# A change to a kernel

A Trainium2 kernel in raw Bass for eight cores. Each change is traced through the code before it is run; then its result is given, and at the end why.

## The inputs

From the reference program:

~~~python
kernel_name = 'mk_seq_postln_d1_jaxref_1024_0634b2'
def setup_inputs(seed: int = 0):
    np.random.seed(seed)
    _w = jnp.asarray
    def _L0_attn_setup():
        import jax, jax.numpy as jnp
        import numpy as np
        B, S, E, H, D = (2, 2048, 1024, 16, 64)
        key = jax.random.key(seed)
        ks = jax.random.split(key, 9)
        sc = 0.02
        return {'x': jax.random.normal(ks[0], (B, S, E), dtype=jnp.float32), 'Wq': jax.random.normal(ks[1], (H, E, D), dtype=jnp.float32) * sc, 'bq': jax.random.normal(ks[2], (H, D), dtype=jnp.float32) * sc, 'Wk': jax.random.normal(ks[3], (H, E, D), dtype=jnp.float32) * sc, 'bk': jax.random.normal(ks[4], (H, D), dtype=jnp.float32) * sc, 'Wv': jax.random.normal(ks[5], (H, E, D), dtype=jnp.float32) * sc, 'bv': jax.random.normal(ks[6], (H, D), dtype=jnp.float32) * sc, 'Wo': jax.random.normal(ks[7], (E, E), dtype=jnp.float32) * sc, 'bo': jax.random.normal(ks[8], (E,), dtype=jnp.float32) * sc}
    _L0_attn_in = _L0_attn_setup()
    def _L0_ffn_setup():
        import jax, jax.numpy as jnp
        import numpy as np
        DIM = 1024
        HIDDEN = 3072
        SCALE = 1.0 / 127.0
        def _dequant(w_int, dtype):
            return w_int.astype(dtype) * jnp.asarray(SCALE, dtype)
        key = jax.random.key(seed)
        k_x, k_g, k_u, k_d = jax.random.split(key, 4)
        x = jax.random.normal(k_x, (4, 2048, DIM), dtype=jnp.float32)
        w_gate = jax.random.randint(k_g, (HIDDEN, DIM), -127, 128, dtype=jnp.int32)
        w_up = jax.random.randint(k_u, (HIDDEN, DIM), -127, 128, dtype=jnp.int32)
        w_down = jax.random.randint(k_d, (DIM, HIDDEN), -127, 128, dtype=jnp.int32)
        return {'x': x, 'w_gate': w_gate, 'w_up': w_up, 'w_down': w_down}
    _L0_ffn_in = _L0_ffn_setup()
    _d = {
        "L0_attn_x": _L0_attn_in["x"],
        "L0_attn_Wq": _L0_attn_in["Wq"],
        "L0_attn_bq": _L0_attn_in["bq"],
        "L0_attn_Wk": _L0_attn_in["Wk"],
        "L0_attn_bk": _L0_attn_in["bk"],
        "L0_attn_Wv": _L0_attn_in["Wv"],
        "L0_attn_bv": _L0_attn_in["bv"],
        "L0_attn_Wo": _L0_attn_in["Wo"],
        "L0_attn_bo": _L0_attn_in["bo"],
        "L0_ffn_w_gate": _L0_ffn_in["w_gate"],
        "L0_ffn_w_up": _L0_ffn_in["w_up"],
        "L0_ffn_w_down": _L0_ffn_in["w_down"],
    }
    _x0 = _d["L0_attn_x"]
    _d["L0_attn_x"] = jax.random.normal(jax.random.fold_in(jax.random.key(seed), 1), (4, 4096, 1024), dtype=_x0.dtype)
    del _x0
    return _d
~~~

## The kernel

This version passes the check below. Parts that the changes do not touch are left out, as marked.

~~~python
import itertools
import numpy as np
import ml_dtypes
from contextlib import ExitStack
import concourse.bass as bass
import concourse.mybir as mybir
from concourse.bass_utils import run_bass_kernel_spmd
F32 = mybir.dt.float32
BF16 = mybir.dt.bfloat16
I32 = mybir.dt.int32
AF = mybir.ActivationFunctionType
ALU = mybir.AluOpType
SEQ, EMB, NHEAD, DHEAD, HID = 4096, 1024, 16, 64, 3072
NPAIR, NEC, NHC = 8, 8, 24
NTC = SEQ // 128
NQ = 2176
SCALE = 0.125
FS2 = 1.0 / (127.0 * 127.0)
EPS = 1e-5
NSLOT = 11
STEP = 2
LAG = 16
PROJECTED = 7
NROWS = 7
NOUT = 4
SBUF0 = 16512
KB = 1024
class Role:
    def __init__(self, rows, sets, parts, ny2):
        self.rows = rows
        self.n = sum(b - a for a, b in rows)
        self.keys = max(b for _, b in rows)
        self.chunks = self.keys // 128
        self.xblocks = [(k, min(512, self.keys - k)) for k in range(0, self.keys, 512)]
        self.blocks = []
        self.spans = []
        q0 = 0
        for a, b in rows:
            self.blocks += [(q0 + r - a, min(256, b - r), r // 128) for r in range(a, b, 256)]
            for a1, b1 in ((a, min(b, 1024)), (max(a, 1024), b)):
                self.spans += [(q0 + r - a, min(512, b1 - r)) for r in range(a1, b1, 512)]
            q0 += b - a
        self.sets = sets
        self.nset = sum(sets)
        self.parts = parts
        self.ny2 = ny2
    def key(self, q):
        for a, b in self.rows:
            if q < b - a:
                return a + q
            q -= b - a
ROLES = (Role(((768, 2944),), (9, 8), (384, 512), 3),
         Role(((0, 768), (2944, 4096)), (8, 7), (512, 448), 4))
class Plan:
    SCORES, PRODUCTS, CHANGE, EXP, MASK, EVICT, DIVIDE, STATS, NORM = 1, 0.28, 0.5, 4.72, 1.5, 3.5, 3.2, 3.6, 4
    LINK = 1.2
    def __init__(self, role):
        self.role = role
        self.quarters = []
        self.block_end = []
        for p in range(NPAIR):
            for b, (_, n, k0) in enumerate(role.blocks):
                for kc in range(k0 + n // 128):
                    for qt in range(max(kc - k0, 0), n // 128):
                        self.quarters.append((p, b, kc, qt))
                self.block_end.append(len(self.quarters) - 1)
        n = len(self.quarters)
        self.tiles = [range(h, min(h + 4, n)) for h in range(0, n, 4)]
        ends = sorted({t[-1] for t in self.tiles} | set(self.block_end))
        self.pv_count = {h: i + 1 for i, h in enumerate(ends)}
        self.steps = -(-len(self.tiles) // STEP)
        self.masked = {}
        self.for_scores = {}
        self.for_products = {}
        self.need = {}
        for h, (p, b, kc, qt) in enumerate(self.quarters):
            if self.diagonal(h):
                self.masked.setdefault(h // 4, len(self.masked))
            span = b if p == 0 else max(j for j, (q0, _) in enumerate(role.spans) if q0 <= role.blocks[b][0])
            for u in (('K', p, kc // 4), ('Q', p, span)):
                if u not in self.need:
                    self.for_scores.setdefault(h, []).append(u)
                    self.need[u] = h // (4 * STEP)
            u = ('V', p // 2, kc // 2)
            if u not in self.need:
                self.for_products.setdefault(h, []).append(u)
                self.need[u] = h // (4 * STEP) + 1
        self.units = []
        self.unit_no = {}
        self.first_of = set()
        self.bank = []
        self.before = []
# ... lines 93 to 97 left out
        self.pass_end = []
        q0 = 0
        for half, part in enumerate(role.parts):
            q1 = q0 + 128 * role.sets[half]
            parts = range(q0, q1, part)
            early = range(4) if half == 0 else range(0)
            for q in parts:
                self.waves += [(half * NHC + i, q, part) for i in early]
            for i in range(len(early), NHC):
                self.waves += [(half * NHC + i, q, part) for q in parts]
            self.pass_end.append(len(self.waves) - 1)
            q0 = q1
        first = self._first_units()
        for i, u in enumerate(first):
            self._unit(*u, bank=i % 3)
        self.nfirst = len(first)
        self._attention()
        self._network()
    def size(self, u):
        if u[0] == 'K':
            return self.role.xblocks[u[2]][1] // 64
        if u[0] == 'Q':
            return self.q_rows(u)[1] // 64
        if u[0] == 'V':
            return 4 * len(self.v_chunks(u))
        return dict(W=8, Y=24, T=2)[u[0]]
    def q_rows(self, u):
        return self.role.blocks[u[2]][:2] if u[1] == 0 else self.role.spans[u[2]]
    def v_chunks(self, u):
        return range(2 * u[2], min(2 * u[2] + 2, self.role.chunks))
    def diagonal(self, h):
        _, b, kc, qt = self.quarters[h]
        return kc == self.role.blocks[b][2] + qt
    def _first_units(self):
        if self.role is ROLES[0]:
            return [('K', 0, 0), ('V', 0, 0), ('V', 0, 1), ('K', 1, 0), ('K', 0, 1), ('Q', 0, 0), ('V', 0, 2),
                    ('V', 0, 3)]
        out = []
        for i in range(7):
            out += [('K', 0, i), ('V', 0, 2 * i), ('V', 0, 2 * i + 1)]
            if i == 0:
                out += [('K', 1, 0), ('Q', 0, 0), ('Q', 0, 1)]
            else:
                out += [('K', 1, i)]
            if i == 1:
                out += [('Q', 0, 2)]
        return out + [('Q', 0, 3)]
    def _attention(self):
        n, nb = len(self.tiles), len(self.role.blocks)
        shares = self._shares()
        norms = {}
# ... lines 149 to 154 left out
        def on_dve(when, long, what):
            nonlocal dve
            for x in sorted(x for x in later if x[0] <= when):
                later.remove(x)
                dve = max(dve, x[0]) + x[1]
                self.dve.append(x[2])
                if x[2][0] == 'M':
                    mask_end[x[2][1]] = dve + self.LINK
            if what:
                dve = max(dve, when) + long
                self.dve.append(what)
            return dve + self.LINK
        def seen(h):
            m = h // 4
            if not self.diagonal(h):
                return exp_end[m] + self.LINK
            if m not in mask_end:
                when, long, _ = next(x for x in later if x[2] == ('M', m))
                return max(dve, when) + long + self.LINK
            return mask_end[m]
        for g in range(self.steps):
            here = range(STEP * g, min(STEP * g + STEP, n))
            begin = max(clock, exp_end.get(STEP * g - 3, 0))
            for m in here:
                clock = max(clock, exp_end.get(m - 3, 0)) + self.SCORES
                act = exp_end[m] = max(act, clock) + self.EXP
                self.pe.append(('S', m))
                self.act.append(('X', m))
                if m in self.masked:
                    later.append((act + self.LINK, self.MASK * sum(self.diagonal(h) for h in self.tiles[m]),
                                  ('M', m)))
            for qt in norms.get(g - 1, ()):
                self.act.append(('R', qt))
                later.append((act + 4, self.NORM, ('N', qt)))
            clock += self.CHANGE
            for m in range(max(STEP * g - STEP, 0), STEP * g):
                ready += self.tiles[m]
            queue = list(shares.get(g, ()))
            while queue or ready and (clock < begin + STEP * self.EXP or len(ready) > LAG):
                on_dve(clock, 0, None)
                may_u = queue and (queue[0][1] > 0 or clock >= bank_free)
                p_time = 0
                if ready:
                    p_time = seen(ready[0])
                    if self._first(ready[0]):
                        p_time = max(p_time, o_free)
                may_p = ready and clock >= p_time
                border = any(self._first(h) for h in ready[1:])
                if not may_u and not may_p:
                    if not queue and self._first(ready[0]) and g < self.steps - 1:
                        break
                    clock = min(([bank_free] if queue else []) + ([p_time] if ready else []))
                elif may_u and not (may_p and border):
                    u, first, last = queue.pop(0)
                    if first == 0:
                        self._new(*u)
                        done = self.quarters[ready[0]] if ready else self.quarters[4 * STEP * g]
                        assert u[0] != 'V' or done[0] >= 2 * u[1] - 2, u
                        assert u[0] != 'W' or ('P', self.block_end[nb * 7 + u[1] // 2]) in self.pe, u
                    no = self.unit_no[u]
                    self.pe.append(('U', (no, first, last)))
                    clock += last - first
                    if last == self.size(u):
                        bank_free = on_dve(clock + self.LINK, self.EVICT, ('E', no))
                        if u[0] == 'W':
                            later.append((dve + 0.1, self.STATS, ('A', no)))
                        if u[0] == 'W' and u[2] == 1:
                            norms.setdefault(g, []).append(u[1])
                else:
                    h = ready.pop(0)
                    block = self._products(h)
                    clock += self.PRODUCTS
                    if block is not None:
                        o_free = on_dve(clock + self.LINK, self.DIVIDE, ('D', block))
            clock += self.CHANGE
        self.late_p = ready + [h for m in here for h in self.tiles[m]]
        on_dve(max([x[0] for x in later], default=0), 0, None)
        done = {what for what in self.dve if what[0] == 'N'}
        self.late = [qt for g in sorted(norms) for qt in norms[g] if ('N', qt) not in done]
    def _first(self, h):
        return self.quarters[h][2:] == (0, 0)
    def _products(self, h):
        self.pe.append(('P', h))
        if h not in self.block_end:
            return None
        return self.block_end.index(h)
    def _shares(self):
        out = {}
        nb = len(self.role.blocks)
        def last_step(p):
            return self.block_end[nb * p + nb - 1] // (4 * STEP)
        units = []
        for u, need in self.need.items():
            if u in self.unit_no:
                continue
            kind, a, i = u
            first = 0
            if kind in 'KQ' and a >= 2:
                first = last_step(a - 2)
            elif kind == 'V' and a >= 2:
                first = last_step(2 * a - 3) + 5
            units.append((first, need, u))
        begin = last_step(NPAIR - 2) + PROJECTED
        units = [(first, min(need, begin), u) for first, need, u in units]
        self._spread(out, sorted(units, key=lambda x: x[1]), range(begin))
        rows = []
        for qt in range(NROWS):
            first = self.block_end[nb * (NPAIR - 1) + qt // 2] // (4 * STEP) + 6
            rows += [(first, self.steps, ('W', qt, 0)), (first, self.steps, ('W', qt, 1))]
            if qt:
                rows.append((first, self.steps, ('T', qt - 1)))
        self._spread(out, rows, range(begin, self.steps))
        return out
    def _spread(self, out, units, steps):
        units = list(units)
        flow = [self.size(u) for _, _, u in units]
        left = 0
        needs = [need for _, need, _ in units]
        now, done = None, 0
        for g in steps:
            here = out[g] = []
            total, rate = 0, 0.0
            for need, size in zip(needs, flow):
                total += size
                rate = max(rate, total / max(need - g, 1))
            left += rate
            for k, size in enumerate(flow):
                part = min(size, rate)
                flow[k] -= part
                rate -= part
            while now or units:
                must = (now or units[0])[1] <= g + 1
                if not now:
                    may = [x for x in units if x[0] <= g]
                    if not may or left < 2 and not must:
                        break
                    now = may[0]
                    units.remove(now)
                size = self.size(now[2])
                share = size - done if must or left >= size - done - 2.5 or size < 8 else 4
                here.append((now[2], done, done + share))
                done += share
                left -= share
                if done < size:
                    break
                assert g < now[1], (g, now)
                now, done = None, 0
                if left < 8 and not (units and units[0][1] <= g + 1):
                    break
        assert not units and not now
    def _waves(self, *ws):
        for w in ws:
            self.pe.append(('G', w))
            self.act.append(('G', w))
            self.dve.append(('H', w))
    def _network(self):
        role = self.role
        ring = itertools.cycle((4, 3, 0))
        def unit(*u):
            self._unit(*u, bank=next(ring))
# ... lines 315 to 321 left out
        for qt in self.late:
# ... lines 323 to 325 left out
        w = 0
        for qt in range(NROWS, role.nset):
            if qt > NROWS:
                unit('W', qt, 0)
# ... lines 330 to 334 left out
            w += 1
        unit('T', role.nset - 2)
        self.dve.append(('N', role.nset - 1))
        self._waves(w, w + 1, w + 2)
        unit('T', role.nset - 1)
        w += 3
        q0 = 0
        for half in range(2):
            self._waves(*range(w, self.pass_end[half] + 1))
            w = self.pass_end[half] + 1
            for qt in range(q0, q0 + role.sets[half]):
                unit('Y', qt, 0)
                if qt > q0:
                    self.dve.append(('N', role.nset + qt - 1))
                unit('Y', qt, 1)
                self.act.append(('R', role.nset + qt))
            if half == 0:
                self._waves(w)
                w += 1
            self.dve.append(('N', role.nset + qt))
            q0 += role.sets[half]
    def _new(self, *unit, bank=0):
        no = self.unit_no[unit] = len(self.units)
        if unit[:2] not in {u[:2] for u in self.units}:
            self.first_of.add(unit)
        self.units.append(unit)
        self.bank.append(bank)
        self.before.append(self.last_in[bank])
        self.last_in[bank] = no
        return no
    def _unit(self, *unit, bank=0):
        u = self._new(*unit, bank=bank)
        self.pe.append(('U', (u, 0, self.size(unit))))
        self.dve.append(('E', u))
        if unit[0] in 'WY':
            self.dve.append(('A', u))
    def done(self, *unit):
        return self.unit_no[unit] + 1
    def all_done(self, kind, a):
        return max(no for no, u in enumerate(self.units) if u[:2] == (kind, a)) + 1
def build():
    nc = bass.Bass("TRN2", target_bir_lowering=False)
    es = ExitStack()
    d = {}
    for name, shape, dt in [
        ('x', (8, 128, NEC, 512), F32), ('xq', (NQ, EMB), F32),
        ('wq', (NPAIR, 128, NEC, 128), F32), ('wk', (NPAIR, 128, NEC, 128), F32),
        ('wv', (4, 128, NEC, 256), F32), ('wo', (128, NPAIR, EMB), F32),
        ('bq', (128, NPAIR), F32), ('bk', (128, NPAIR), F32),
        ('bo', (128, EMB), F32), ('bv', (128, 4, 256), F32),
        ('wg', (NHC, 128, NEC, 128), I32), ('wu', (NHC, 128, NEC, 128), I32),
        ('wd', (128, NHC, EMB), I32),
        ('mk', (128, 128), BF16), ('ident', (128, 128), BF16), ('role', (1, 1), I32),
    ]:
        d[name] = nc.dram_tensor(name, list(shape), dt, kind="ExternalInput").ap()
    y = nc.dram_tensor('y', [NQ, EMB], F32, kind="ExternalOutput").ap()
    es.enter_context(nc.sbuf_tensor('arena', [128, 207 * KB], mybir.dt.uint8))
    ps_s = [es.enter_context(nc.psum_tensor(f'ps_s{i}', [128, 2, 512], F32)) for i in range(3)]
    ps_u = es.enter_context(nc.psum_tensor('ps_u', [128, 512], F32))
    bank_o = es.enter_context(nc.psum_tensor('bank_o', [128, 512], F32))
    ps_o = bank_o[:, 0:260].rearrange("p (q h f) -> p q h f", q=2, h=2)
    unit_banks = [ps_u[:], ps_s[2][:, 0, :], ps_s[2][:, 1, :], ps_s[0][:, 0, :], ps_s[0][:, 1, :]]
    def sem(name):
        return es.enter_context(nc.semaphore(name))
# ... lines 399 to 411 left out
    sem_unit = sem('sem_unit')
# ... lines 413 to 432 left out
    def place(name, kb, shape, dt):
        return nc.alloc_sbuf_tensor_at(name, list(shape), dt, offset=SBUF0 + int(kb * KB))
    wgb = place('wgb', 80, [128, 4, NEC, 128], BF16)
    wub = place('wub', 88, [128, 4, NEC, 128], BF16)
    V2 = place('V2', 96, [128, 2, NTC, 4, 65], BF16)
    wo_sb = place('wo_sb', 96, [128, NPAIR, EMB], BF16)
    x01 = place('x01', 80, [128, NEC, 1024], BF16)
    wq_sb = place('wq_sb', 152.5, [128, 2, NEC, 128], BF16)
    wk_sb = place('wk_sb', 156.5, [128, 2, NEC, 128], BF16)
    wv_sb = place('wv_sb', 160.5, [128, 2, NEC, 256], BF16)
    xq_sb = [place(f'xq_sb{i}', kb, [128, EMB], F32)
             for i, kb in enumerate((160.5, 164.5, 191.5, 195.5, 199.5, 64, 68, 72, 76, 52, 56, 60))]
    PT = place('PT', 168.5, [128, NSLOT, 2, 512], BF16)
    o_nat = place('o_nat', 203.5, [128, NOUT, 2, 128], BF16)
    gs = place('gs', 203.5, [128, 2, 512], BF16)
    ident = place('ident_sb', 206, [128, 128], BF16)
    mask_sb = place('mask_sb', 206.25, [128, 128], BF16)
    bv_sb = place('bv_sb', 199.5, [128, 4, 256], F32)
    rec = place('rec', 206.5, [128, 2, 2, 2], F32)
    bq_sb = place('bq_sb', 206.6875, [128, NPAIR], F32)
    bk_sb = place('bk_sb', 206.71875, [128, NPAIR], F32)
    eps_sb = place('eps_sb', 206.75, [128, 1], F32)
    st = place('st', 206.78125, [128, 2, 2, 6], F32)
    mv = place('mv', 206.875, [128, 2, 2], F32)
    ln_sb = place('ln_sb', 206.90625, [128, 2, 1], F32)
    rs = place('rs', 206.9375, [128, 2, 1], F32)
    consts = [('bq', bq_sb), ('bk', bk_sb), ('mk', mask_sb), ('ident', ident)]
    def programs(r):
        role = ROLES[r]
        plan = Plan(role)
        nq, ny2, nblock = role.n, role.ny2, len(role.blocks)
        ntile = len(plan.tiles)
        rows_pass = 128 * max(role.sets)
        def place(name, kb, shape, dt):
            return nc.alloc_sbuf_tensor_at(f'{name}_{r}', list(shape), dt, offset=SBUF0 + int(kb * KB))
        o_allT = place('o_allT', 0, [128, NPAIR, nq], BF16)
        x1T = place('x1T', 0, [128, NEC, nq], BF16)
        x2 = place('x2', (34, 32)[r], [128, NEC, role.keys - 1024], BF16)
        x1 = place('x1', (34, 32)[r], [128, role.nset, EMB], BF16)
        y2 = place('y2', (68, 64)[r], [128, ny2, EMB], F32)
        y1 = place('y1', (124, 129)[r], [128, 2, (1280, EMB)[r]], F32)[:, :, 0:EMB]
        hT = place('hT', 96, [128, NHC, rows_pass], BF16)
        K2T = place('K2T', 129, [128, 2, role.keys], BF16)
        Q2T = place('Q2T', (140.5, 145)[r], [128, 2, nq], BF16)
        wd_sb = place('wd_sb', (150, 144)[r], [128, NHC, EMB], BF16)
        def xT(ec, k, n):
            return x01[:, ec, k:k + n] if k + n <= 1024 else x2[:, ec, k - 1024:k + n - 1024]
        def hslot(hc):
            return (hc + 8) % NHC
        def pass_row(q):
            return q if q < 128 * role.sets[0] else q - 128 * role.sets[0]
        def xq_slot(qt):
            return qt if qt < 12 else qt - 8
        def block_rows(b):
            return b // nblock, *role.blocks[b % nblock][:2]
        def ot_count(b):
            return 16 * (b // NOUT + 1)
        def sync_program(sp):
            for b in range(NPAIR * nblock):
                sp.wait_ge(sem_o, b + 1)
                p, q, n = block_rows(b)
                sp.dma_start(o_allT[:, p, q:q + n].rearrange("p (q k) -> p q k", k=128),
                             o_nat[:, b % NOUT, 0:n // 128].rearrange("p q f -> p (q f)"),
                             transpose=True).then_inc(sem_ot[b % NOUT], 16)
            last = role.nset - 1
            for j in range(last):
                sp.wait_ge(sem_n, role.nset + j + 1)
                sp.dma_start(y[j * 128:(j + 1) * 128], y2[:, j % ny2]).then_inc(sem_y[j % ny2], 16)
            sp.wait_ge(sem_n, role.nset + last + 1)
            sp.dma_start(y[last * 128:(last + 1) * 128, 0:512], y2[:, last % ny2, 0:512]).then_inc(sem_last[0], 16)
            for i in range(ny2):
                sp.wait_ge(sem_y[i], 16 * len(range(i, last, ny2)))
        def gpsimd_program(pool):
            def load_qk(p):
                if p >= 2:
                    pool.wait_ge(sem_unit, plan.all_done('K', p - 2))
                    pool.wait_ge(sem_unit, plan.all_done('Q', p - 2))
                pool.dma_start(wk_sb[:, p % 2], d['wk'][p]).then_inc(sem_wk[p % 2], 16)
                pool.dma_start(wq_sb[:, p % 2], d['wq'][p]).then_inc(sem_wq[p % 2], 16)
            def load_v(g):
                if g >= 2:
                    pool.wait_ge(sem_unit, plan.all_done('V', g - 2))
                pool.dma_start(wv_sb[:, g % 2], d['wv'][g]).then_inc(sem_wv[g % 2], 16)
            def load_x(b):
                k, n = role.xblocks[b]
                pool.dma_start(x2[:, :, k - 1024:k + n - 1024], d['x'][b][:, :, 0:n]).then_inc(sem_xin[b], 16)
            def load_bo(qt):
                pool.dma_start(xq_sb[xq_slot(qt)][:], d['bo']).then_inc(sem_bo[xq_slot(qt)], 16)
            def add_rows(qt):
                slot = xq_slot(qt)
                pool.wait_ge(sem_bo[slot], 16 * (qt // 12 + 1))
                pool.dma_start(xq_sb[slot][:], d['xq'][qt * 128:(qt + 1) * 128],
                               accum_op=ALU.add).then_inc(sem_xq[slot], 16)
            def load_gu(i):
                if i >= 4:
                    pool.wait_ge(sem_u, max(w for w, x in enumerate(plan.waves) if x[0] == i - 4) + 1)
                hc = i % NHC
                pool.dma_start(wgb[:, i % 4], d['wg'][hc]).then_inc(sem_wgu[i % 4], 16)
                pool.dma_start(wub[:, i % 4], d['wu'][hc]).then_inc(sem_wgu[i % 4], 16)
# ... lines 532 to 534 left out
            for a in range(2):
                pool.memset(V2[:, a, :, :, 64:65], 1.0).then_inc(sem_preset, 1)
            for b in range(3, len(role.xblocks)):
                load_x(b)
            if r == 0:
# ... lines 540 to 545 left out
            load_v(3)
            for p in range(4, NPAIR):
                load_qk(p)
            pool.wait_ge(sem_pv, plan.pv_count[plan.block_end[nblock * 6 - 1]])
            pool.dma_start(wo_sb[:], d['wo']).then_inc(sem_wo, 16)
            pool.wait_ge(sem_ev, plan.all_done('V', 3))
# ... lines 552 to 561 left out
            for qt in range(5, 12):
                add_rows(qt)
            for qt in range(12, role.nset):
                pool.wait_ge(sem_ev, plan.done('W', xq_slot(qt), 1))
                load_bo(qt)
                add_rows(qt)
            def load_wd(c):
                pool.dma_start(wd_sb[:, 4 * c:4 * c + 4], d['wd'][:, 4 * c:4 * c + 4]).then_inc(sem_wd, 16)
            pool.wait_ge(sem_pv, len(plan.pv_count))
            for c in range(3):
                load_wd(c)
            load_gu(4)
            for c in range(3, 6):
                load_wd(c)
                load_gu(2 + c)
            for i in range(8, 2 * NHC):
                load_gu(i)
        def tensor_program(pe):
            def busy(n):
                for _ in range(n):
                    pe.matmul(ps_s[0][:, 0, :], PT[:, 0, 0, 0:128], PT[:, 0, 0, :], start=True, stop=True)
            seen_exp = seen_ev = seen_o = seen_ot = 0
            def project(unit, ps, first, last):
                kind, a, i = unit
                size = plan.size(unit)
                if kind == 'K':
                    if first == 0:
                        if unit in plan.first_of:
                            pe.wait_ge(sem_wk[a % 2], 16 * (a // 2 + 1))
# ... lines 591 to 594 left out
                    k, n = role.xblocks[i]
                    for ec in range(NEC * first // size, NEC * last // size):
                        if a == 0 and i == 0 and ec % 2 == 0:
                            if ec:
                                busy(5)
                            pe.wait_ge(sem_x0[ec // 2], 16)
                        inst = pe.matmul(ps[:, 0:n], wk_sb[:, a % 2, ec, :], xT(ec, k, n),
                                         start=(ec == 0), stop=(ec == NEC - 1))
                elif kind == 'Q':
                    q0, n = plan.q_rows(unit)
                    k = role.key(q0)
                    if first == 0:
                        if unit in plan.first_of:
                            pe.wait_ge(sem_wq[a % 2], 16 * (a // 2 + 1))
                        if a == 0 and k + n > 512:
                            pe.wait_ge(sem_xin[(k + n - 1) // 512], 16)
                    for ec in range(NEC * first // size, NEC * last // size):
                        inst = pe.matmul(ps[:, 0:n], wq_sb[:, a % 2, ec, :], xT(ec, k, n),
                                         start=(ec == 0), stop=(ec == NEC - 1))
                else:
                    if first == 0 and unit in plan.first_of:
                        if a == 0:
                            busy(8)
                        pe.wait_ge(sem_wv[a % 2], 16 * (a // 2 + 1))
                    for j in range(2 * first, 2 * last):
                        h, ec = j // NEC, j % NEC
                        c = 2 * i + h
                        inst = pe.matmul(ps[:, h * 256:(h + 1) * 256],
                                         xT(ec, c * 128, 128),
                                         wv_sb[:, a % 2, ec, :],
                                         start=(ec == 0), stop=(ec == NEC - 1))
                return inst
            def rows_out(unit, ps, first, last):
                nonlocal seen_ot
                _, qt, half = unit
                if unit == ('W', 0, 0):
                    pe.wait_ge(sem_wo, 16)
                b = nblock * 7 + qt // 2
                if b >= seen_ot:
                    seen_ot = b + 1
                    if qt == 0:
                        for i in range(b - NOUT + 1, b):
                            pe.wait_ge(sem_ot[i % NOUT], ot_count(i))
                    pe.wait_ge(sem_ot[b % NOUT], ot_count(b))
                for hdc in range(first, last):
                    inst = pe.matmul(ps, o_allT[:, hdc, qt * 128:(qt + 1) * 128],
                                     wo_sb[:, hdc, half * 512:(half + 1) * 512],
                                     start=(hdc == 0), stop=(hdc == NPAIR - 1))
                return inst
            def transposed(qt, ps):
                pe.wait_ge(sem_n, qt + 1)
                out = ps.bitcast(BF16).rearrange("p (e k) -> p e k", k=128)
                for ec in range(NEC):
                    inst = pe.transpose(out[:, ec, :], x1[:, qt, ec * 128:(ec + 1) * 128], ident[:])
                return inst
            def down(unit, ps):
                _, qt, half = unit
                if qt == 0 and half == 0:
                    pe.wait_ge(sem_wd, 16 * 6)
                if half == 0:
                    last = max(w for w, (i, q, n) in enumerate(plan.waves)
                               if q <= 128 * qt + 127 < q + n and i % NHC == NHC - 1)
                    pe.wait_ge(sem_h, last + 1)
                q = pass_row(128 * qt)
                for hc in range(NHC):
                    inst = pe.matmul(ps, hT[:, hslot(hc), q:q + 128],
                                     wd_sb[:, hc, half * 512:(half + 1) * 512],
                                     start=(hc == 0), stop=(hc == NHC - 1))
                return inst
            def scores(m):
                nonlocal seen_exp, seen_ev
                if m - 2 > seen_exp:
                    seen_exp = m - 2
                    pe.wait_ge(sem_exp, m - 2)
# ... lines 669 to 672 left out
                while h <= plan.tiles[m][-1]:
                    p, b, kc, qt = plan.quarters[h]
                    n = 2 if h < plan.tiles[m][-1] and plan.quarters[h + 1][:3] == (p, b, kc) else 1
                    for k in range(n):
                        for u in plan.for_scores.get(h + k, ()):
                            if plan.done(*u) > seen_ev:
                                seen_ev = plan.done(*u)
                                pe.wait_ge(sem_ev, plan.done(*u))
                    c, q = 128 * (h % 4), role.blocks[b][0] + 128 * qt
                    for i in range(2):
                        rows = slice(64 * i, 64 * i + 64)
                        inst = pe.matmul(ps_s[m % 3][:, i, c:c + 128 * n],
                                         K2T[rows, p % 2, kc * 128:(kc + 1) * 128],
                                         Q2T[rows, p % 2, q:q + 128 * n],
                                         start=True, stop=True, tile_position=(64 * i, 0))
                    h += n
                inst.then_inc(sem_s, 1)
            def products(h):
# ... lines 691 to 693 left out
                if h == 0:
                    pe.wait_ge(sem_preset, 3)
                if kc == 0 and qt == 0 and nblock * p + b > seen_o:
                    seen_o = nblock * p + b
                    pe.wait_ge(sem_o, nblock * p + b)
                for u in plan.for_products.get(h, ()):
                    if plan.done(*u) > seen_ev:
                        seen_ev = plan.done(*u)
                        pe.wait_ge(sem_ev, plan.done(*u))
                if plan.diagonal(h):
                    if not any(plan.diagonal(k) for k in range(4 * m, h)):
                        seen_exp = max(seen_exp, m + 1)
                        pe.wait_ge(sem_mask, plan.masked[m] + 1)
                elif m + 1 > seen_exp:
# ... lines 708 to 717 left out
            def wave(w):
                nonlocal seen_ev
                i, q, n = plan.waves[w]
                hc = i % NHC
                if w == 0:
                    pe.wait_ge(sem_exp, ntile)
                if w == min(k for k, x in enumerate(plan.waves) if x[0] == i):
                    pe.wait_ge(sem_wgu[i % 4], 32 * (i // 4 + 1))
                if hc == 0 and plan.done('T', (q + n - 1) // 128) > seen_ev:
# ... lines 727 to 740 left out
            for what, no in plan.pe:
                if what == 'U':
                    no, first, last = no
                    unit, ps = plan.units[no], unit_banks[plan.bank[no]]
                    if first == 0 and plan.before[no] is not None and plan.before[no] + 1 > seen_ev:
                        seen_ev = plan.before[no] + 1
                        pe.wait_ge(sem_ev, seen_ev)
                    if first == 0 and plan.bank[no] >= 3 and (ntile - 1) // 3 * 3 + 1 > seen_exp:
                        seen_exp = (ntile - 1) // 3 * 3 + 1
                        pe.wait_ge(sem_exp, seen_exp)
                    if unit[0] == 'W':
                        inst = rows_out(unit, ps, first, last)
                    elif unit[0] == 'T':
                        inst = transposed(unit[1], ps)
                    elif unit[0] == 'Y':
                        inst = down(unit, ps)
                    else:
                        inst = project(unit, ps, first, last)
                    if last == plan.size(unit):
                        inst.then_inc(sem_unit, 1)
                elif what == 'S':
                    scores(no)
                elif what == 'P':
                    products(no)
                else:
                    wave(no)
        def scalar_program(act):
            act.wait_ge(sem_preset, 3)
            for what, no in plan.act:
# ... lines 770 to 775 left out
                elif what == 'R':
# ... lines 777 to 780 left out
                    act.activation(rs[:, no % 2], ln_sb[:, no % 2], AF.Exp,
                                   scale=-0.5).then_inc(sem_rs, 1)
                else:
                    if no < 2:
                        for b in range(NPAIR * nblock - NOUT, NPAIR * nblock):
                            if b % NOUT // 2 == no:
                                act.wait_ge(sem_ot[b % NOUT], ot_count(b))
# ... lines 788 to 791 left out
                    act.activation(gs[:, no % 2, 0:n], ps_s[1 + no % 2][:, 0, 0:n], AF.Silu,
                                   scale=1.0 / 127.0).then_inc(sem_silu, 1)
            last = role.nset - 1
            act.wait_ge(sem_n, 2 * role.nset + 1)
            act.dma_start(y[last * 128:(last + 1) * 128, 512:EMB], y2[:, last % ny2, 512:EMB]).then_inc(sem_last[1], 16)
        def vector_program(dve):
            def project(unit, ps):
# ... lines 799 to 803 left out
                elif kind == 'Q':
                    q, n = plan.q_rows(unit)
                    dve.tensor_scalar(Q2T[:, a % 2, q:q + n], ps[:, 0:n],
                                      bq_sb[:, a:a + 1], None, ALU.add).then_inc(sem_ev, 1)
                else:
                    c = plan.v_chunks(unit)
                    if a < 2 and unit in plan.first_of:
                        dve.wait_ge(sem_bv[a], 16)
                    dve.tensor_add(V2[:, a % 2, c[0]:c[-1] + 1, :, 0:64],
                                   ps[:, 0:256 * len(c)].rearrange("p (c h f) -> p c h f", h=4, f=64),
                                   bv_sb[:, a].rearrange("p (h f) -> p h f", f=64).unsqueeze(1)
                                   .broadcast_to([128, len(c), 4, 64])).then_inc(sem_ev, 1)
            def normalised(b):
                dve.wait_ge(sem_pv, plan.pv_count[plan.block_end[b]])
                n = block_rows(b)[2] // 128
                dve.reciprocal(rec[:, b % 2, 0:n], ps_o[:, 0:n, :, 64]).then_inc(sem_rec, 1)
                if b >= NOUT:
                    dve.wait_ge(sem_ot[b % NOUT], ot_count(b - NOUT))
                dve.wait_ge(sem_rec, b + 1)
                dve.tensor_mul(o_nat[:, b % NOUT, 0:n].rearrange("p q (h f) -> p q h f", f=64),
                               ps_o[:, 0:n, :, 0:64],
                               rec[:, b % 2, 0:n].unsqueeze(3).broadcast_to([128, n, 2, 64])).then_inc(sem_o, 1)
            def statistics(row, half, norm):
                dve.bn_stats(st[:, norm % 2, half, :], row).then_inc(sem_bn, 1)
                if half == 1:
                    dve.wait_ge(sem_bn, 2 * norm + 2)
                    dve.bn_aggr(mv[:, norm % 2, :], st[:, norm % 2]).then_inc(sem_mv, 1)
            def rows_out(unit, ps, no):
                _, qt, half = unit
                cols = slice(half * 512, (half + 1) * 512)
                if half == 0:
                    dve.wait_ge(sem_xq[xq_slot(qt)], 16 * (qt // 12 + 1))
                    if qt >= 2:
                        dve.wait_ge(sem_n, qt - 1)
                dve.tensor_add(y1[:, qt % 2, cols], ps, xq_sb[xq_slot(qt)][:, cols]).then_inc(sem_ev, 1)
            def down(unit, ps, no):
                _, qt, half = unit
                cols = slice(half * 512, (half + 1) * 512)
                if half == 0 and qt >= ny2:
                    dve.wait_ge(sem_y[qt % ny2], 16 * (qt // ny2))
                dve.scalar_tensor_tensor(y2[:, qt % ny2, cols], ps, FS2, x1[:, qt, cols],
                                         ALU.mult, ALU.add).then_inc(sem_ev, 1)
            dve.wait_ge(sem_const, 16 * len(consts))
            for what, no in plan.dve:
                if what == 'E':
# ... lines 849 to 857 left out
                    elif unit[0] == 'Y':
                        down(unit, ps, no)
                    else:
                        project(unit, ps)
                elif what == 'A':
# ... lines 863 to 865 left out
                    if kind == 'W':
                        statistics(y1[:, qt % 2, cols], half, qt)
                    else:
                        statistics(y2[:, qt % ny2, cols], half, role.nset + qt)
                elif what == 'M':
                    dve.wait_ge(sem_exp, no + 1)
# ... lines 872 to 879 left out
                elif what == 'N':
                    dve.wait_ge(sem_rs, no + 1)
                    if no < role.nset:
                        src, dst = y1[:, no % 2], x1[:, no]
                    else:
                        src = dst = y2[:, (no - role.nset) % ny2]
                    for cols in ((slice(0, EMB),) if no < 2 * role.nset - 1 else (slice(0, 512), slice(512, EMB))):
                        dve.tensor_scalar(dst[:, cols], src[:, cols], mv[:, no % 2, 0:1], rs[:, no % 2],
                                          ALU.subtract, ALU.mult).then_inc(sem_n, 1)
                else:
                    i, q, n = plan.waves[no]
                    dve.wait_ge(sem_u, no + 1)
# ... lines 892 to 894 left out
                    q = pass_row(q)
                    dve.tensor_mul(hT[:, hslot(i % NHC), q:q + n], ps_s[1 + no % 2][:, 1, 0:n],
                                   gs[:, no % 2, 0:n]).then_inc(sem_h, 1)
        return sync_program, gpsimd_program, tensor_program, scalar_program, vector_program
# ... lines 899 to 901 left out
        def _(sp):
            for name, dst in consts:
                sp.dma_start(dst[:], d[name]).then_inc(sem_const, 16)
            sp.dma_start(bv_sb[:, 0], d['bv'][:, 0]).then_inc(sem_bv[0], 16)
            role = sp.alloc_register('role_sp')
            sp.reg_load(role, d['role'][0:1, 0:1])
            with sp.If_eq(role, 1):
                roles[1][0](sp)
            with sp.Else():
                roles[0][0](sp)
            for i in range(2):
                sp.wait_ge(sem_last[i], 16)
# ... lines 914 to 931 left out
        def _(pe):
            role = pe.alloc_register('role_pe')
            pe.reg_load(role, d['role'][0:1, 0:1])
            pe.wait_ge(sem_zero, 1)
            for _ in range(24):
                pe.matmul(ps_s[0][:, 0, :], PT[:, 0, 0, 0:128], PT[:, 0, 0, :], start=True, stop=True)
            with pe.If_eq(role, 1):
                roles[1][2](pe)
            with pe.Else():
                roles[0][2](pe)
        @block.scalar
        def _(act):
            role = act.alloc_register('role_act')
            act.reg_load(role, d['role'][0:1, 0:1])
            with act.If_eq(role, 1):
                roles[1][3](act)
            with act.Else():
                roles[0][3](act)
        @block.vector
        def _(dve):
            role = dve.alloc_register('role_dve')
            dve.reg_load(role, d['role'][0:1, 0:1])
            dve.memset(PT[:, 0, 0, :], 0.0).then_inc(sem_zero, 1)
            with dve.If_eq(role, 1):
                roles[1][4](dve)
            with dve.Else():
                roles[0][4](dve)
    es.close()
    return nc
def _prep_shared(inp):
# ... lines 962 to 973 left out
    def qk_tiles(W):
        fm = np.ascontiguousarray(np.transpose(W, (1, 0, 2)).reshape(EMB, EMB))
        out = np.empty((NPAIR, 128, NEC, 128), np.float32)
        for p in range(NPAIR):
            blk = fm[:, 128 * p:128 * (p + 1)]
            out[p] = blk.reshape(NEC, 128, 128).transpose(1, 0, 2)
        return np.ascontiguousarray(out)
# ... lines 981 to 1000 left out
def own_rows(r):
    return np.concatenate([np.arange(a, b) for a, b in ROLES[r].rows])
# ... lines 1003 to 1025 left out
~~~

## The check

Each version is built for the chip and then run in the instruction-level simulator with its race detector on. The run must end, and the outputs must be finite and agree with the reference within bounds. A version can fail by a data race, a semaphore race, a deadlock, NaN or inf, wrong values, a read of memory that it has not written, or a refusal by the build. The simulator fills memory that was never written with NaN and refuses most reads of bytes that still belong to an earlier tile.

## Change 1, to the kernel above

~~~diff
--- before.py
+++ after.py
@@ -13,7 +13,7 @@
 SEQ, EMB, NHEAD, DHEAD, HID = 4096, 1024, 16, 64, 3072
 NPAIR, NEC, NHC = 8, 8, 24
 NTC = SEQ // 128
-NQ = 2176
+NQ = 2304
 SCALE = 0.125
 FS2 = 1.0 / (127.0 * 127.0)
 EPS = 1e-5
@@ -36,8 +36,8 @@
         self.spans = []
         q0 = 0
         for a, b in rows:
-            self.blocks += [(q0 + r - a, min(256, b - r), r // 128) for r in range(a, b, 256)]
             for a1, b1 in ((a, min(b, 1024)), (max(a, 1024), b)):
+                self.blocks += [(q0 + r - a, min(256, b1 - r), r // 128) for r in range(a1, b1, 256)]
                 self.spans += [(q0 + r - a, min(512, b1 - r)) for r in range(a1, b1, 512)]
             q0 += b - a
         self.sets = sets
@@ -49,8 +49,8 @@
             if q < b - a:
                 return a + q
             q -= b - a
-ROLES = (Role(((768, 2944),), (9, 8), (384, 512), 3),
-         Role(((0, 768), (2944, 4096)), (8, 7), (512, 448), 4))
+ROLES = (Role(((384, 2688),), (9, 9), (384, 384), 2),
+         Role(((0, 384), (2688, 4096)), (7, 7), (448, 448), 4))
 class Plan:
     SCORES, PRODUCTS, CHANGE, EXP, MASK, EVICT, DIVIDE, STATS, NORM = 1, 0.28, 0.5, 4.72, 1.5, 3.5, 3.2, 3.6, 4
     LINK = 1.2
@@ -467,13 +467,13 @@
             return nc.alloc_sbuf_tensor_at(f'{name}_{r}', list(shape), dt, offset=SBUF0 + int(kb * KB))
         o_allT = place('o_allT', 0, [128, NPAIR, nq], BF16)
         x1T = place('x1T', 0, [128, NEC, nq], BF16)
-        x2 = place('x2', (34, 32)[r], [128, NEC, role.keys - 1024], BF16)
-        x1 = place('x1', (34, 32)[r], [128, role.nset, EMB], BF16)
-        y2 = place('y2', (68, 64)[r], [128, ny2, EMB], F32)
+        x2 = place('x2', (36, 32)[r], [128, NEC, role.keys - 1024], BF16)
+        x1 = place('x1', (36, 32)[r], [128, role.nset, EMB], BF16)
+        y2 = place('y2', (72, 64)[r], [128, ny2, EMB], F32)
         y1 = place('y1', (124, 129)[r], [128, 2, (1280, EMB)[r]], F32)[:, :, 0:EMB]
         hT = place('hT', 96, [128, NHC, rows_pass], BF16)
         K2T = place('K2T', 129, [128, 2, role.keys], BF16)
-        Q2T = place('Q2T', (140.5, 145)[r], [128, 2, nq], BF16)
+        Q2T = place('Q2T', (140, 145)[r], [128, 2, nq], BF16)
         wd_sb = place('wd_sb', (150, 144)[r], [128, NHC, EMB], BF16)
         def xT(ec, k, n):
             return x01[:, ec, k:k + n] if k + n <= 1024 else x2[:, ec, k - 1024:k + n - 1024]
@@ -482,7 +482,7 @@
         def pass_row(q):
             return q if q < 128 * role.sets[0] else q - 128 * role.sets[0]
         def xq_slot(qt):
-            return qt if qt < 12 else qt - 8
+            return qt if qt < 12 else qt - 9
         def block_rows(b):
             return b // nblock, *role.blocks[b % nblock][:2]
         def ot_count(b):
~~~

### Trace

1. The diff, hunk by hunk.
- `NQ` goes 2176 → 2304: the shapes of `xq` and `y`.
- `self.blocks` is now built inside the loop that splits at key 1024. It feeds `quarters`, `block_end`, `o_nat` slots, `sem_o`, `sem_ot` and `Q` units of pair 0.
- `ROLES`: role 0 has rows 384..2688, sets (9, 9), parts 384, `ny2` 2. Role 1 has rows 0..384 and 2688..4096, sets (7, 7), parts 448, `ny2` 4.
- `x2`, `x1`, `y2`, `Q2T` of role 0 move.
- `xq_slot` maps `qt >= 12` to `qt - 9`.

2. Shapes. Role 0: n = 2304, 18 row tiles, keys 2688, 21 chunks, six x blocks, the last of 128. Role 1: n = 384 + 1408 = 1792, 14 row tiles, keys 4096. Parts divide the passes: 1152 = 3·384, 896 = 2·448. `NQ` covers both roles.

3. Blocks by hand.
- Role 0, keys 384..1024: (0,256,3), (256,256,5), (512,128,7). Keys 1024..2688: (640,256,8), (896,256,10), (1152,256,12), (1408,256,14), (1664,256,16), (1920,256,18), (2176,128,20). `nblock` = 10.
- Role 1, range (0,384): (0,256,0), (256,128,2); its part above 1024 is empty. Range (2688,4096): (384,256,21), (640,256,23), (896,256,25), (1152,256,27), (1408,256,29), (1664,128,31). `nblock` = 8.
A 128-row block now stands in the middle of both lists. In the old roles the only 128-row block was the last one.

4. Does a Q operand straddle `x01` and `x2`? Role 0's block 2 ends at key 1024 and block 3 starts there. For later pairs the spans are (0,512), (512,128), (640,512)...; block 1 lies in span 0, block 2 in span 1, block 3 in span 2. The split in the loop does its work here, and `xT` gets one legal tensor each time.

5. Space, role 0, in KiB. `o_allT`: 8·2304·2 bytes = 36, 0..36. `x2`: 8·1664·2 = 26, 36..62. `x1`: 18·2 = 36, 36..72. `y2`: 2·4 = 8, 72..80, up to `wgb` at 80. `K2T`: 2·2688·2 = 10.5, 129..139.5. `Q2T`: 9, 140..149. `hT`: 24·1152·2 = 54, 96..150, where `wd_sb` begins. `y1` occupies 124..128 and 129..133; 21 chunks of V2 slot 1 end at 112.25 + 21·520 bytes, about 122.9. Role 1's `x1` is 32..60 and `Q2T` 145..152. No overlap arises from the sizes.

6. Does `x1` clobber `xq_sb` rows still needed? Role 0's row 8 is at 52..54, the first half of slot 9, which W(9) reads. Cols 0:512 are read by W(9,0), cols 512: by W(9,1). The place of N 8 is in left-out lines of `_network`; row 8 touches only cols 0:512, so N 8 after W(9,0) is harmless, but its place is not printed. Rows 14, 15 lie on slot 5, last used by qt 14; rows 16, 17 on slot 6, last used by qt 15. Slots 7 and 8 (qt 16, 17) lie under `y2`, written only after all W units. Slot 3 for qt 12 is reloaded behind `done('W', 3, 1)`, and `sem_bo` reaches 32 as awaited.

7. `ny2` = 2: `down` for qt 2 waits `sem_y[0]` at 16. The store of row 0 needs N(nset + 0), which `_network` places between Y(1,0) and Y(1,1), ahead of Y(2,0). No cycle follows.

8. Who guards the read of `o_allT`? `rows_out` computes `b = nblock * 7 + qt // 2` and waits `pe.wait_ge(sem_ot[b % NOUT], ot_count(b))`. This assumes two row tiles in every block but the last. Role 1's real map is qt 0,1 → block 0; 2 → 1; 3,4 → 2; 5,6 → 3; 7,8 → 4; and so on. The formula gives qt 3 → 1, qt 5 → 2, qt 7 → 3. Odd rows from 3 on wait for a block too early. Role 0 slips in the same way from qt 5.

9. Role 1, W(3,0), with values. Block 2 of pair 7 has number 58, and the sync program writes `o_allT[:, 7, 384:640]` with a transpose counted on `sem_ot[2]`. W(3,0) reads `o_allT[:, 7, 384:512]` at `hdc` = 7. Its `b` is 57. W(2,0) has already set `seen_ot` to 58, so `b >= seen_ot` is false and there is no wait at all. The previous PE waits are 53..56 at qt 0 and 57 at qt 2. None is on 58, and 54, the other number on `sem_ot[2]`, is an earlier count.

10. Is 58 ordered by another path? DVE's `normalised(62)` waits `ot_count(58)`. PE learns of it at the first product of block 63 through `sem_o`, or by an evacuation that DVE performs after `normalised(62)`. So where does W(3,0) stand? Pair 7's quarters per block are 3, 3, 45, 49, 53, 57, 61, 32, cumulative 3, 6, 51, 100, 153, 210, 271, 303. With 8 quarters a step, block 62 ends near relative step 34, and its division comes after that. Row units start at `last_step(6) + 7` and share about 31 steps. They total 7·16 + 6·2 = 124 columns of work, about 4 a step. Before W(3,0) stand 48 for W0..W2 and 4 for T0, T1, so it falls near relative step 20. Block 62's division has not been issued. At that point DVE has reached only about block 60, whose wait is for 56.

11. Does the queue of transposes help? Number 57 complete says nothing of 58: it was issued earlier. The Trainium skill's DMA page says one DMA on an engine is not ordered against a later dependent one, and that the completion semaphore is what orders. A PE wait on `sem_o` covers DVE's write of `o_nat`, not the DMA's write of `o_allT`. So the write of block 58 and PE's read have no order, although block 2's products finish around step 8 and the data may often be there.

12. Other rows. Role 1's W(5,0) needs 59, which DVE waits for in `normalised(63)`; it falls near step 29, also too early. Role 0's W(5) needs block 73, covered from block 78's first product near step 21..22, or by an evacuation that DVE performs after `normalised(77)`, about where W(5) falls; that one is open. In the network part the ACT waits on the last four blocks reach PE through the waves, `sem_h` and `sem_ev`, as far as printed lines show, so later rows are mostly sheltered.

13. Builder checks. The assertion in `_attention` uses the same `u[1] // 2`, so it does not notice. In `_spread`, units due next step are forced with `must`, so the earlier needs (Q(0,1) at step 1, Q(0,2) at step 2) are met at g = 0 and 1. No cycle shows: role 1's Q(0,2) now waits `sem_xin[5]`, a load that no unit gates in the printed lines.

14. Weighing. The unordered read of `o_allT` by W(3,0) against the transpose of block 58 in role 1 follows from printed lines and holds on every schedule near the estimate. Wrong values would need the DMA to be very late, so the race detector should meet it first. N 8's place is a lesser doubt. Forecast: a data race on `o_allT` between the sync queue's transpose and PE's output projection.

Verdict before the run: it fails with a data race (chance of passing: 7 in 100).

### Result

The version failed with a data race.

~~~text
RaceCondition: Single-core race (core 0)
READ(o_allT_1_87) without proper synchronization with prior op WRITE(o_allT_1_87) that updates sem_ot2 to 240, but this READ only waited on sem_ot2 >= 224. The prior op is SDMA packets on HWDGE queue of SP (qSPDynamicHW) engines 0,1,2,3,4,5,6,7,8,9,10,11,12,13,14,15 (#63 on engine 0).
Prior Instruction I-227 :  SP DmaTransposeAnt out=[dt.bfloat16@o_allT_1_87_set+12928:[[14336, 128], [128, 2], [1, 128]]] in=[dt.bfloat16@o_nat_64_set+512:[[1024, 128], [1, 256]]] tile_src_rows=16 tile_src_cols=128  update:S[sem_ot2]+=16
Current Instruction I-11486 :  PE Matmult out=[dt.float32@ps_u_set:[[512, 128], [1, 512]]] in=[dt.bfloat16@wo_sb_46_set+7168:[[8192, 128], [1, 512]], dt.bfloat16@o_allT_1_87_set+12928:[[14336, 128], [1, 128]]] start_tensor_calc=False stop_tensor_calc=True tile_size=(128, 128) tile_position=(0, 0)  update:S[sem_unit]++1
~~~

## Trying a fix

Step 9 found it: the read at offset 12928 (7·1792 + 384) is W(3,0), block 58 needs `sem_ot2` at 240, only 224 was awaited. A row-to-block lookup must replace all three printed `qt // 2` or `u[1] // 2`. Role 1's `hT` also overlaps `wo_sb` and moves.

~~~diff
--- before.py
+++ after.py
@@ -45,4 +45,6 @@
         self.parts = parts
         self.ny2 = ny2
+    def block_of(self, qt):
+        return next(b for b, (q0, n, _) in enumerate(self.blocks) if 128 * qt < q0 + n)
     def key(self, q):
         for a, b in self.rows:
@@ -144,4 +146,5 @@
         return out + [('Q', 0, 3)]
     def _attention(self):
+        role = self.role
         n, nb = len(self.tiles), len(self.role.blocks)
         shares = self._shares()
@@ -211,5 +214,5 @@
                         done = self.quarters[ready[0]] if ready else self.quarters[4 * STEP * g]
                         assert u[0] != 'V' or done[0] >= 2 * u[1] - 2, u
-                        assert u[0] != 'W' or ('P', self.block_end[nb * 7 + u[1] // 2]) in self.pe, u
+                        assert u[0] != 'W' or ('P', self.block_end[nb * 7 + role.block_of(u[1])]) in self.pe, u
                     no = self.unit_no[u]
                     self.pe.append(('U', (no, first, last)))
@@ -260,5 +263,5 @@
         rows = []
         for qt in range(NROWS):
-            first = self.block_end[nb * (NPAIR - 1) + qt // 2] // (4 * STEP) + 6
+            first = self.block_end[nb * (NPAIR - 1) + self.role.block_of(qt)] // (4 * STEP) + 6
             rows += [(first, self.steps, ('W', qt, 0)), (first, self.steps, ('W', qt, 1))]
             if qt:
@@ -472,5 +475,5 @@
         y2 = place('y2', (72, 64)[r], [128, ny2, EMB], F32)
         y1 = place('y1', (124, 129)[r], [128, 2, (1280, EMB)[r]], F32)[:, :, 0:EMB]
-        hT = place('hT', 96, [128, NHC, rows_pass], BF16)
+        hT = place('hT', (96, 98)[r], [128, NHC, rows_pass], BF16)
         K2T = place('K2T', 129, [128, 2, role.keys], BF16)
         Q2T = place('Q2T', (140, 145)[r], [128, 2, nq], BF16)
@@ -630,5 +633,5 @@
                 if unit == ('W', 0, 0):
                     pe.wait_ge(sem_wo, 16)
-                b = nblock * 7 + qt // 2
+                b = nblock * 7 + role.block_of(qt)
                 if b >= seen_ot:
                     seen_ot = b + 1
~~~

Each row tile now waits for its own block, whose products precede it, so no cycle arises. With 896 rows, role 1's `hT` slot 8 began at 110 KiB, inside `wo_sb` (96 to 112), while waves and output projections interleave; from 98 it begins at 112 and the tensor ends at 140, below `wd_sb` at 144. The remaining risk is in left-out lines: further guards tied to the old blocks, or the place of N 8. Chance of passing: 77 in 100.

The patched version passed the check.

The patched version passed; it was not run on a chip. It cures the fault: PE now awaits the transpose of the block that holds the row tile, once per block, and no part of the change is given up. Moving role 1's `hT` to 98 was not tested alone, so its need is not proven by the run. The forecast's "while waves and output projections interleave" rests partly on left-out lines of `_network`.

## Why change 1 failed

By the Trainium skill's DMA page, data has landed only once the full completion count is awaited. Before the change only the last block of each role had 128 rows, so `qt // 2` was exact and that wait covered each row tile.

A chip is exposed too, since nothing orders the transpose before the matmul. The estimate leaves many steps between them, so stale data there is possible, not shown.

The trace in hindsight. The forecast was right. Steps 8 and 9 decided it, and the message settles step 10's doubt about another path.

Step 5 is false: "No overlap arises from the sizes." Role 1's `rows_pass` falls from 1024 to 896, so `hslot(0)` = 8 starts at 96 + 14 = 110, inside `wo_sb`, 96..112. Whether early waves write there before the last W reads depends partly on left-out `_network` lines, and neither result shows it. The patched version starts role 1's `hT` at 98; that line has no part in the reported race.

Step 6 on N 8 and step 12 on the network part rested on left-out lines. The message does not report step 12's W(5) cases. Role 1's follows from printed lines: W(4,0) waits for 58 and W(5,0) adds no wait, while `normalised(63)` comes only after the last products. Role 0's rests on the estimate and stays open.

To carry over. When a change to the row ranges or to the splitting leaves a short block mid-list, recheck every `qt // 2` that turns a row tile into a block number, whether for a wait, for the placing of a unit or for an assertion. When a pass's row count shrinks, recompute where each `hT` slot starts against `wo_sb`.
